# A change to a kernel

A Trainium2 kernel in raw Bass. Each change is traced through the code before it is run; then its result is given, and at the end why.

## The inputs

The reference program's inputs, by name, type and shape:

~~~text
L0_attn_x: float32 [4, 512, 128]
L0_attn_W_in: float32 [128, 128]
L0_attn_b_in: float32 [128]
L0_attn_log_A: float32 [128]
L0_attn_B_vec: float32 [128]
L0_attn_C: float32 [128, 128]
L0_attn_D: float32 [128]
L0_ffn_w_gate: float32 [352, 128]
L0_ffn_w_up: float32 [352, 128]
L0_ffn_w_down: float32 [128, 352]
L1_attn_Wq: float32 [128, 1024]
L1_attn_Wk: float32 [128, 1024]
L1_attn_Wv: float32 [128, 1024]
L1_attn_pre_proj: float32 [16, 16]
L1_attn_post_proj: float32 [16, 16]
L1_attn_mem_k: float32 [16, 16, 64]
L1_attn_mem_v: float32 [16, 16, 64]
L1_attn_Wo: float32 [1024, 128]
L1_attn_bo: float32 [128]
L1_ffn_w12: float32 [8, 256, 128]
L1_ffn_w3: float32 [8, 128, 128]
L1_ffn_shared_w1: float32 [512, 128]
L1_ffn_shared_w2: float32 [512, 128]
L1_ffn_shared_w3: float32 [128, 512]
L1_ffn_router_w: float32 [8, 128]
L1_ffn_expert_bias: float32 [8]
~~~

## The kernel

This version passes the check below. Parts that the changes do not touch are left out, as marked.

~~~python
import concourse.bass as bass
from concourse import mybir
from contextlib import ExitStack
F32 = mybir.dt.float32
I32 = mybir.dt.int32
ALU = mybir.AluOpType
ACT = mybir.ActivationFunctionType
AX = mybir.AxisListType
P = 128
B, T, D = 4, 512, 128
TT = T // P
FI, QB = 352, 16
FCH = [(0, 128), (128, 128), (256, 96)]
H, DH, MEM, TOPK = 16, 64, 16, 64
C = H * DH // P
NE, RH, SH = 8, 128, 4
UNITS = NE + SH
W = MEM + T
NT = [MEM + P * (t + 1) for t in range(TT)]
OFF = [sum(NT[:t]) for t in range(TT)]
STOT = sum(NT)
DOWN = 2.0 ** -64
HIDDEN = -2.0 ** -4
LOW = -3e38
WIN = 16
AIM = TOPK - (WIN + 1) / 2
DEAD = 4.0
SAMPLE = (48, 96)
EPS = 1e-5
def mix_jobs():
    return iter(range(10))
def unit(i):
    return divmod(i, UNITS)
def mixed_layers_kernel(nc, xT, W_in, b_in, log_A, B_vec, Cm, Dv, w_gate, w_up, w_down, WqT, WkT, WvT,
                        pre, post, memkT, memvT, Wo, bo, w12T, w3T, s1T, s2T, s3T, rwT, ebias, steer, outT):
    ctx = ExitStack()
    with ctx:
        def sb(name, shape, dt=F32):
            return ctx.enter_context(nc.sbuf_tensor(name, shape, dt))
        def pb(name, cols):
            return ctx.enter_context(nc.psum_tensor(name, [P, cols], F32))
        names = {}
        def sem(name):
            if name not in names:
                names[name] = ctx.enter_context(nc.semaphore(name))
            return names[name]
        ident = sb("ident", [P, P])
# ... lines 48 to 72 left out
        AT = sb("AT", [P, H, D])
        G = sb("G", [P, H, MEM])
# ... lines 75 to 86 left out
        sq = sb("sq", [P, B, T])
# ... lines 88 to 94 left out
        Y = [sb(f"Y{i}", [P, W]) for i in range(2)]
# ... lines 96 to 98 left out
        Sx = [sb(f"Sx{i}", [P, TT, W]) for i in range(2)]
        Ex = [sb(f"Ex{i}", [P, TT, W]) for i in range(2)]
        h_tok = [x[:, :, :].rearrange("p t n -> p (t n)")[:, 0:TT * FI].rearrange("p (t f) -> p t f", t=TT) for x in Sx + Ex]
        work = sb("work", [P, TT, W])
        qe = work[:, :, :].rearrange("p t n -> p (t n)")[:, 0:TT * FI]
        steer_s = sb("steer_s", [P, 5, TT])
        size = sb("size", [P, TT])
        step_w = sb("step_w", [P, TT])
        nthr = [sb(f"nthr{i}", [P, TT]) for i in range(2)]
        thr = sb("thr", [P, TT])
        delta = sb("delta", [P, TT])
        clip = sb("clip", [P, TT])
        signs = [sb(f"signs{i}", [P, TT]) for i in range(2)]
        unread = [sb(f"unread{i}", [P, STOT], mybir.dt.bfloat16) for i in range(2)]
        over = sb("over", [P, TT])
        pos = sb("pos", [P, TT])
        iota = sb("iota", [P, WIN])
        top = sb("top", [P, TT, WIN])
# ... lines 117 to 119 left out
        missed = sb("missed", [1, TT + 1], I32)
        top_all = sb("top_all", [P, TOPK])
        rmax = sb("rmax", [P, TT])
        nmax = [sb(f"nmax{i}", [P, TT]) for i in range(2)]
        rsum = sb("rsum", [P, TT])
        rinv = [sb(f"rinv{i}", [P, TT]) for i in range(2)]
        rest = sb("rest", [P, W])
        PT = [turned[:, i, :] for i in range(3)]
        RT = B * TT
        score = sb("score", [P, RT, NE])
        sbias = sb("sbias", [P, RT, NE])
        cmpg = Sx[0][:, :, :].rearrange("p t n -> p (t n)")[:, 0:RT * NE * NE].rearrange("p (t a c) -> p t a c", t=RT, a=NE)
        cmpe = Sx[1][:, :, :].rearrange("p t n -> p (t n)")[:, 0:RT * NE * NE].rearrange("p (t a c) -> p t a c", t=RT, a=NE)
# ... lines 133 to 141 left out
        bF = pb("bF", 512)
        bG = pb("bG", 512)
# ... lines 144 to 164 left out
        LOADED = {k: 16 * len(v) for k, v in loads.items()}
        @block.sync
        def _(sp):
            for b in range(B):
                sp.dma_start(xr[:, b, :], xT[b, :, :]).then_inc(sem(f"x_loaded{b}"), 16)
                for key in {0: ("w_small", "w_qk"), 3: ("w_fp4",)}.get(b, ()):
                    for dst, src in loads[key]:
                        sp.dma_start(dst, src).then_inc(sem(key), 16)
            for key in ("w_vo", "w_moe"):
                for dst, src in loads[key]:
                    sp.dma_start(dst, src).then_inc(sem(key), 16)
            for b in range(B):
                sp.wait_ge(sem("out_ready"), b + 1)
                sp.dma_start(outT[b, :, :], xc[:, b, :]).then_inc(sem("stored"), 16)
            sp.wait_ge(sem("stored"), 16 * B)
        @block.tensor
        def _(pe):
            pe.sem_inc(sem("s_done"), 8)
            pe.sem_inc(sem("found_read"), 2)
            pe.sem_inc(sem("pv_done"), 2)
            jobs = mix_jobs()
            def mix(k=1):
                for _ in range(k):
                    j = next(jobs)
                    pe.wait_ge(sem("mix_ready"), C * j + 1)
                    if j:
                        pe.wait_ge(sem("mix_copied"), j)
                    for i in range(1 if j < 9 else 2):
                        for c in range(C):
                            pe.wait_ge(sem("mix_ready"), C * j + c + 1)
                            if j < 8:
                                last = mm(bH[:, :], (wk_s if j < 4 else wv_s)[:, c, :], mixed[:, c, :, :], start=c == 0, stop=c == C - 1)
                            elif j == 8:
                                last = mm(bH[:, 0:H * MEM], wq_s[:, c, :], mixed[:, c, 0:2, :], start=c == 0, stop=c == C - 1)
                            else:
                                last = mm(bH[:, i * P:i * P + P], mixed[:, c, i, :], wo_s[:, c, :], start=c == 0, stop=c == C - 1)
                            if j < 9:
                                last.then_inc(sem("mix_used"), 1)
                    pe.drain().then_inc(sem("mix_done"), 1)
            def means(q, extra=0):
                for b in range(B):
                    if q == 0:
                        pe.wait_ge(sem(f"x_loaded{b}"), 16)
                    else:
                        pe.wait_ge(sem("res_ready"), B * (q - 1) + b + 1)
                    mm(quad[b], mean_w[:, :], xr[:, b, :], start=True, stop=True).then_inc(sem("ln_mean"), 1)
                mix(extra)
                for b in range(B):
                    pe.wait_ge(sem("ln_sq"), B * q + b + 1)
                    if b == 3:
                        pe.wait_ge(sem("ln_std"), B * q + 1)
                    mm(octo[4 + b % 3], mean_w[:, :], sq[:, b, :], start=True, stop=True).then_inc(sem("ln_var"), 1)
            pe.wait_ge(sem("const_ready"), 1)
            means(0)
# ... lines 219 to 251 left out
            def gate_up(b):
                pe.wait_ge(sem("xqT_copied"), b + 1)
                for t in range(TT):
                    i = TT * b + t
                    if i >= 2:
                        pe.wait_ge(sem("h_tok_done"), i - 1)
                    mm(quad[i % 2][:, 0:FI], sq[:, b, t * P:t * P + P], guT[:, 0, :], start=True, stop=True)
                    mm(quad[2 + i % 2][:, 0:FI], sq[:, b, t * P:t * P + P], guT[:, 1, :], start=True, stop=True).then_inc(sem("gu_done"), 1)
# ... lines 260 to 278 left out
            with pe.Fori(0, B) as b:
                pe.wait_ge(sem("xb_ready"), b + 1)
                mm(bH[:, :], zero_w[:, :], xb[:, :], start=True, stop=False)
                def keys(n, ph):
                    g = H * b + n
                    pe.wait_ge(sem("y_staged"), g + 1)
                    at = n if isinstance(n, int) else 3
                    if at == 0:
                        pe.wait_ge(sem("v_copied"), g + 2)
                    elif at < 3:
                        pe.wait_ge(sem("y_copied"), g)
                    else:
                        pe.wait_ge(sem("v_copied"), g)
                    mm(bE[:, :], AT_st[ph][:, :], xb[:, :], start=True, stop=True).then_inc(sem("y_done"), 1)
                def projected(n, ph):
                    g = H * b + n
                    if isinstance(n, int) and n > H - 3:
                        pe.wait_ge(sem("v_copied"), g + 2)
                    else:
                        pe.wait_ge(sem("y_copied"), g + 3)
                    for jt in range(TT):
                        last = mm(bE[:, jt * P:jt * P + P], xb[:, jt * P:jt * P + P], Bw[:, bass.ds(n, 1), :].rearrange("p a d -> p (a d)"), start=True, stop=True)
                    last.then_inc(sem("v_done"), 1)
                def scores(n, ph):
                    g = H * b + n
                    pe.wait_ge(sem("y_copied"), g + 1)
                    pe.wait_ge(sem("s_free"), 4 * g + 4)
                    for t in range(TT):
                        x_t = xb[:, t * P:t * P + P]
                        if t < 2:
                            mm(bA[:, OFF[t]:OFF[t] + NT[t]], x_t, Y[ph][:, 0:NT[t]], start=True, stop=True).then_inc(sem("s_done"), 1)
                        elif t == 2:
                            mm(bB_[:, 0:NT[t]], x_t, Y[ph][:, 0:NT[t]], start=True, stop=True).then_inc(sem("s_done"), 1)
                        else:
                            pe.wait_ge(sem("found_read"), g + 1)
                            mm(bCD[:, 0:512], x_t, Y[ph][:, 0:512], start=True, stop=True)
                            mm(bCD[:, 512:W], x_t, Y[ph][:, 512:W], start=True, stop=True).then_inc(sem("s_done"), 1)
                def values(n, ph):
                    g = H * b + n
                    pe.wait_ge(sem("pn_ready"), g + 1)
                    def turn(bank, col, t, jt):
                        a = MEM + jt * P
                        return nc.tensor.transpose(bank[:, col:col + P], Ex[ph][:, t, a:a + P], ident[:, :])
                    for t in range(TT):
                        last = turn(bF, t * P, t, 0)
                    last.then_inc(sem("pt_done"), 1)
                    for t in range(1, TT):
                        last = turn(bG, (t - 1) * P, t, 1)
                    last.then_inc(sem("pt_done"), 1)
                    pe.wait_ge(sem("v_copied"), g + 3)
                    pe.wait_ge(sem("pt_copied"), 3 * g + 1)
                    mm(bH[:, :], U_st[ph][:, 0, :], PT[0][:, :], start=False, stop=False)
                    turn(bF, 0, 2, 2)
                    turn(bF, P, 3, 2)
                    turn(bF, 2 * P, 3, 3).then_inc(sem("pt_done"), 1)
                    pe.wait_ge(sem("pt_copied"), 3 * g + 2)
                    mm(bH[:, P:T], U_st[ph][:, 1, :], PT[1][:, 0:T - P], start=False, stop=False)
                    pe.wait_ge(sem("pt_copied"), 3 * g + 3)
                    mm(bH[:, 2 * P:T], U_st[ph][:, 2, :], PT[2][:, 0:2 * P], start=False, stop=False)
                    mm(bH[:, 3 * P:T], U_st[ph][:, 3, :], PT[2][:, 2 * P:3 * P], start=False, stop=False).then_inc(sem("pv_done"), 1)
                def found(n):
                    pe.wait_ge(sem("picked"), H * b + n + 1)
                    mm(bCD[0:1, 1024 - TT:1024], mean_w[:, 0:1], hit[:, :], start=True, stop=True).then_inc(sem("found_ready"), 1)
                def step(n, ph):
                    at = n if isinstance(n, int) else 1
                    if at >= 1:
                        values(n - 1, 1 - ph)
                    found(n)
                    if at < H - 2:
                        scores(n + 2, ph)
                    projected(n, ph)
                    if at < H - 3:
                        keys(n + 3, 1 - ph)
                keys(0, 0)
                scores(0, 0)
                keys(1, 1)
                scores(1, 1)
                keys(2, 0)
                step(0, 0)
                with pe.Fori(0, (H - 4) // 2) as k:
                    step(2 * k + 1, 1)
                    step(2 * k + 2, 0)
                for n in range(H - 3, H):
                    step(n, n % 2)
                values(H - 1, 1)
                pe.wait_ge(sem("mem_ready"), H * (b + 1))
                for i in range(2):
                    for t in range(TT):
                        last = nc.tensor.transpose((bF, bG)[i][:, t * P:t * P + P], mem_w[:, t, 8 * i:8 * i + 8, :], ident[:, :])
                    last.then_inc(sem("memT_done"), 1)
                for i in range(2):
# ... lines 370 to 384 left out
            def up(i):
                b, u = unit(i)
                if i >= 2:
                    pe.wait_ge(sem("mo_ready"), i - 1)
                if u < NE:
                    w1, w2 = w12_s[:, u, 0:RH], w12_s[:, u, RH:2 * RH]
                    mm(octo[4 + i % 2], onehot[:, u, :], gT[:, b, :], start=True, stop=True)
                else:
                    j = (u - NE) * P
                    w1, w2 = s1_s[:, j:j + P], s2_s[:, j:j + P]
                mm(quad[i % 2], w1, xn[:, b, :], start=True, stop=True)
                mm(quad[2 + i % 2], w2, xn[:, b, :], start=True, stop=True).then_inc(sem("mo_up"), 1)
            up(0)
            for i in range(B * UNITS):
# ... lines 399 to 408 left out
        def _(act):
# ... lines 410 to 426 left out
            def squares(q, extra=0):
                for b in range(B):
                    act.wait_ge(sem("ln_xc"), B * q + b + 1)
                    nc.scalar.activation(sq[:, b, :], xc[:, b, :], ACT.Square).then_inc(sem("ln_sq"), 1)
                mix_copy(extra)
                for b in range(B):
                    act.wait_ge(sem("ln_var"), B * q + b + 1)
                    nc.scalar.activation(sq[:, b, :], octo[4 + b % 3], ACT.Sqrt, bias=eps_c[:, :]).then_inc(sem("ln_std"), 1)
# ... lines 435 to 453 left out
            for b in range(B):
                act.wait_ge(sem("xqT_done"), b + 1)
                nc.scalar.activation(sq[:, b, :], octo[4 + b % 3], cp).then_inc(sem("xqT_copied"), 1)
            def silus(b):
                for i in range(TT * b, TT * b + TT):
                    act.wait_ge(sem("gu_done"), i + 1)
                    nc.scalar.activation(hsilu[:, i % 2, :], quad[i % 2][:, 0:FI], ACT.Silu).then_inc(sem("hsilu_ready"), 1)
            silus(0)
            for b in range(B):
# ... lines 463 to 465 left out
                for k, (o, n) in enumerate(FCH):
                    act.wait_ge(sem("hqT_done"), 3 * b + k + 1)
                    nc.scalar.activation(hqT[0:n, b % 2, k, :], octo[4 + k][0:n, :], cp).then_inc(sem("hqT_copied"), 1)
            squares(2, 1)
            mix_copy(2)
            with act.Fori(0, B) as b:
                def key_copy(n, ph):
                    act.wait_ge(sem("y_done"), H * b + n + 1)
                    nc.scalar.activation(Y[ph][:, MEM:W], bE[:, :], cp).then_inc(sem("y_copied"), 1)
                def value_copy(n, ph):
                    act.wait_ge(sem("v_done"), H * b + n + 1)
                    nc.scalar.activation(U_st[ph][:, :, :], bE[:, :].rearrange("p (t d) -> p t d", t=TT), cp).then_inc(sem("v_copied"), 1)
                def tally(n, ph, i):
                    g = H * b + n
                    act.wait_ge(sem("nthr_ready"), 2 * g + i + 1)
                    for t in range(TT):
                        act.wait_ge(sem("s_free"), TT * g + t + 5)
                        last = nc.scalar.activation(unread[0][:, OFF[t]:OFF[t] + NT[t]], Sx[ph][:, t, 0:NT[t]], ACT.Sign, bias=nthr[ph][:, t:t + 1],
                                                    accum_out=signs[i][:, t:t + 1])
                    last.then_inc(sem("tallied"), 1)
                def count_over(n):
                    for t in range(TT):
                        act.wait_ge(sem("masked"), TT * (H * b + n) + t + 1)
                        nc.scalar.activation(unread[1][:, OFF[t]:OFF[t] + NT[t]], work[:, t, 0:NT[t]], ACT.Identity,
                                             accum_out=over[:, t:t + 1]).then_inc(sem("over_ready"), 1)
                def weigh(n, ph, tiles):
                    g = H * b + n
                    act.wait_ge(sem("pv_done"), g + 1)
                    act.wait_ge(sem("nmax_ready"), g + 1)
                    for t in tiles:
                        nc.scalar.activation(Ex[ph][:, t, 0:NT[t]], Sx[ph][:, t, 0:NT[t]], ACT.Exp,
                                             bias=nmax[ph][:, t:t + 1], scale=1 / DOWN).then_inc(sem("exp_done"), 1)
                def turned_copies(n):
                    for i, (bank, cols) in enumerate(((bF, T), (bG, T - P), (bF, 3 * P))):
                        act.wait_ge(sem("pt_done"), 3 * (H * b + n) + i + 1)
                        nc.scalar.activation(PT[i][:, 0:cols], bank[:, 0:cols], cp).then_inc(sem("pt_copied"), 1)
                def step(n, ph):
                    at = n if isinstance(n, int) else 1
                    count_over(n)
                    if at >= 1:
                        turned_copies(n - 1)
                    if at < H - 1:
                        tally(n + 1, 1 - ph, 0)
                    weigh(n, ph, (0, 1))
                    if at < H - 1:
                        tally(n + 1, 1 - ph, 1)
                    weigh(n, ph, (2, 3))
                    value_copy(n, ph)
                    if at < H - 3:
                        key_copy(n + 3, 1 - ph)
                key_copy(0, 0)
                key_copy(1, 1)
                tally(0, 0, 0)
                tally(0, 0, 1)
                key_copy(2, 0)
# ... lines 521 to 527 left out
                for i in range(2):
                    act.wait_ge(sem("memT_done"), 2 * b + i + 1)
                    nc.scalar.activation(memT[:, i, :], (bF, bG)[i][:, :], cp).then_inc(sem("memT_copied"), 1)
            squares(3)
            act.wait_ge(sem("route_done"), 1)
            nc.scalar.activation(score[:, :, :], bH[:, 0:RT * NE].rearrange("p (t e) -> p t e", t=RT), ACT.Sigmoid).then_inc(sem("score_ready"), 1)
            for b in range(B):
                act.wait_ge(sem("gT_done"), b + 1)
                nc.scalar.activation(gT[:, b, :], quad[b][0:NE, :], cp).then_inc(sem("gT_copied"), 1)
            for i in range(B * UNITS):
                act.wait_ge(sem("mo_up"), i + 1)
                if i >= 2:
                    act.wait_ge(sem("mo_ready"), i - 1)
                nc.scalar.activation(mo_s[:, i % 2, :], quad[i % 2], ACT.Silu).then_inc(sem("mo_silu"), 1)
        @block.vector
        def _(dve):
            V = nc.vector
            dve.sem_inc(sem("s_free"), 4)
            def quantise(view, n):
                g = n // QB
                blocks = view.rearrange("p (g k) -> p g k", k=QB)
                rows = view.shape[0]
                mx, rc, e = qmax[0:rows, 0:g], qrec[0:rows, 0:g], qe[0:rows, 0:n]
                V.tensor_reduce(mx, blocks, AX.X, ALU.max, apply_absolute_value=True)
                dve.drain()
                V.tensor_scalar(mx, mx, 1.0 / 6.0, 1e-12, ALU.mult, ALU.max)
                dve.drain()
                V.reciprocal(rc, mx)
                dve.drain()
                V.tensor_scalar(rc, rc, 1.0 - 2.0 ** -23, None, ALU.mult)
                dve.drain()
                V.tensor_tensor(blocks, blocks, rc.unsqueeze(2).broadcast_to((rows, g, QB)), ALU.mult)
                dve.drain()
                V.tensor_scalar(e.bitcast(I32), view.bitcast(I32), 0x7F800000, None, ALU.bitwise_and)
                dve.drain()
                V.tensor_scalar(e, e, 1.0, 1.5 * 2.0 ** 22, ALU.max, ALU.mult)
                dve.drain()
                V.tensor_tensor(view, view, e, ALU.add)
                dve.drain()
                V.tensor_tensor(view, view, e, ALU.subtract)
                dve.drain()
                return V.tensor_tensor(blocks, blocks, mx.unsqueeze(2).broadcast_to((rows, g, QB)), ALU.mult)
# ... lines 570 to 574 left out
            def centre(q):
                for b in range(B):
                    dve.wait_ge(sem("ln_mean"), B * q + b + 1)
                    V.tensor_tensor(xc[:, b, :], xr[:, b, :], quad[b], ALU.subtract).then_inc(sem("ln_xc"), 1)
            def scale(q):
                for b in range(B):
                    dve.wait_ge(sem("ln_std"), B * q + b + 1)
                    V.reciprocal(sq[:, b, :], sq[:, b, :])
                    dve.drain()
                    V.tensor_tensor(xn[:, b, :], xc[:, b, :], sq[:, b, :], ALU.mult).then_inc(sem("ln_out"), 1)
            for b in range(B):
                dve.wait_ge(sem(f"x_loaded{b}"), 16)
# ... lines 587 to 606 left out
            for b in range(B):
                dve.wait_ge(sem("y_ssm"), b + 1)
                V.tensor_tensor(xr[:, b, :], xr[:, b, :], octo[4 + b % 3], ALU.add).then_inc(sem("res_ready"), 1)
            centre(1)
            scale(1)
# ... lines 612 to 615 left out
            def down_add(b):
                dve.wait_ge(sem("down_done"), b + 1)
                V.tensor_tensor(xr[:, b, :], xr[:, b, :], bE[:, :], ALU.add).then_inc(sem("res_ready"), 1)
            for b in range(B):
                for t in range(TT):
                    i = TT * b + t
                    dve.wait_ge(sem("hsilu_ready"), i + 1)
                    V.tensor_tensor(h_tok[b][:, t, :], hsilu[:, i % 2, :], quad[2 + i % 2][:, 0:FI], ALU.mult).then_inc(sem("h_tok_done"), 1)
                dve.drain()
                quantise(h_tok[b].rearrange("p t f -> p (t f)"), TT * FI).then_inc(sem("hq_ready"), 1)
# ... lines 626 to 632 left out
            with dve.Fori(0, B) as b:
                V.tensor_copy(xb[:, :].unsqueeze(1), xn[:, bass.ds(b, 1), :]).then_inc(sem("xb_ready"), 1)
                def carried_wait(name, value):
                    dve.wait_ge(sem(name), value)
                    dve.sem_inc(sem("dve_passed"), 1)
                def mask(n, ph, tiles):
                    for t in tiles:
                        x = Sx[ph][:, t, 0:NT[t]]
                        V.scalar_tensor_tensor(work[:, t, 0:NT[t]], x, thr[:, t:t + 1], x, ALU.is_ge, ALU.subtract,
                                               reverse1=True).then_inc(sem("masked"), 1)
                def fetch(n, ph):
                    g = H * b + n
                    carried_wait("nmax_ready", g)
                    for t in range(TT):
                        bank = (bA[:, OFF[t]:OFF[t] + NT[t]] if t < 2 else (bB_ if t == 2 else bCD)[:, 0:NT[t]])
                        if not (isinstance(n, int) and n < 2):
                            carried_wait("kept", TT * (g - 2) + t + 1)
                        if t != 1:
                            carried_wait("s_done", 8 + TT * g + max(t + 1, 2))
                        V.tensor_tensor_reduce(out=Sx[ph][:, t, 0:NT[t]], in0=bank, in1=causal[:, W - NT[t]:W], scale=DOWN, scalar=LOW,
                                               op0=ALU.add, op1=ALU.max, accum_out=rmax[:, t:t + 1]).then_inc(sem("s_free"), 1)
                def measure(n, ph):
                    g = H * b + n
                    dve.wait_ge(sem("s_free"), TT * g + 5)
                    V.tensor_reduce(size[:, 0:1], Sx[ph][:, 0, MEM:MEM + SAMPLE[0]], AX.X, ALU.add, apply_absolute_value=True)
                    dve.wait_ge(sem("s_free"), TT * (g + 2))
                    V.tensor_reduce(size[:, 1:TT], Sx[ph][:, 1:TT, MEM:MEM + SAMPLE[1]], AX.X, ALU.add,
                                    apply_absolute_value=True).then_inc(sem("size_ready"), 1)
                    V.tensor_scalar(nmax[ph][:, :], rmax[:, :], -1 / DOWN, None, ALU.mult).then_inc(sem("nmax_ready"), 1)
                def pick_last(n):
                    g = H * b + n
                    dve.wait_ge(sem("over_ready"), TT * (g + 1))
                    V.tensor_tensor(pos[:, :], over[:, :], steer_s[:, 4, :], ALU.add).then_inc(sem("pos_ready"), 1)
                    carried_wait("masked", TT * (g + 1))
                    V.max(top[:, 0, 0:8], work[:, 0, 0:NT[0]]).then_inc(sem("eight"), 1)
                    dve.wait_ge(sem("pos_ready"), g + 1)
                    V.tensor_tensor(pick[:, :, :], iota[:, :].unsqueeze(1).broadcast_to((P, TT, WIN)),
                                    pos[:, :].unsqueeze(2).broadcast_to((P, TT, WIN)), ALU.is_equal).then_inc(sem("pick_ready"), 1)
                    V.max(top[:, 1, 0:8], work[:, 1, 0:NT[1]]).then_inc(sem("eight"), 1)
                    dve.wait_ge(sem("pick_ready"), g + 1)
                    V.tensor_reduce(hit[:, :], pick[:, :, :], AX.X, ALU.add).then_inc(sem("picked"), 1)
                    for t in range(2, TT):
                        V.max(top[:, t, 0:8], work[:, t, 0:NT[t]]).then_inc(sem("eight"), 1)
                    for t in range(TT):
                        carried_wait("eight", TT * g + t + 1)
                        V.match_replace(work[:, t, 0:NT[t]], top[:, t, 0:8], work[:, t, 0:NT[t]], LOW).then_inc(sem("taken"), 1)
                    dve.wait_ge(sem("found_ready"), g + 1)
                    V.tensor_scalar(missed[:, 0:TT], bCD[0:1, 1024 - TT:1024], -float(P), float(P), ALU.mult, ALU.add).then_inc(sem("found_read"), 1)
                    for t in range(TT):
                        carried_wait("taken", TT * g + t + 1)
                        V.max(top[:, t, 8:16], work[:, t, 0:NT[t]]).then_inc(sem("sixteen"), 1)
                        if t == 0:
                            dve.wait_ge(sem("found_read"), g + 3)
                            V.tensor_reduce(missed[:, TT:TT + 1], missed[:, 0:TT], AX.X, ALU.max).then_inc(sem("missed_ready"), 1)
                def last_kept(n):
                    g = H * b + n
                    dve.wait_ge(sem("sixteen"), TT * (g + 1))
                    V.tensor_tensor(top[:, :, :], pick[:, :, :], top[:, :, :], ALU.mult).then_inc(sem("picked_out"), 1)
                def last_kept_sum(n):
                    dve.wait_ge(sem("picked_out"), H * b + n + 1)
                    V.tensor_reduce(kth[:, :], top[:, :, :], AX.X, ALU.add).then_inc(sem("kth_ready"), 1)
                def redo_missed(n, ph):
                    carried_wait("missed_ready", H * b + n + 1)
                    with dve.If(dve.value_load(missed[0:1, TT:TT + 1]) > 0):
                        dve.drain()
                        for t in range(TT):
                            with dve.If(dve.value_load(missed[0:1, t:t + 1]) > 0):
                                src = Sx[ph][:, t, 0:NT[t]]
                                for r in range(TOPK // 8):
                                    V.max(top_all[:, 8 * r:8 * r + 8], src)
                                    dve.drain()
                                    if r < TOPK // 8 - 1:
                                        V.match_replace(rest[:, 0:NT[t]], top_all[:, 8 * r:8 * r + 8], src, LOW)
                                        dve.drain()
                                        src = rest[:, 0:NT[t]]
                                V.tensor_copy(kth[:, t:t + 1], top_all[:, TOPK - 1:TOPK])
                                dve.drain()
                def keep(n, ph):
                    g = H * b + n
                    dve.wait_ge(sem("kth_ready"), g + 1)
                    for t in range(TT):
                        dve.wait_ge(sem("exp_done"), TT * g + t + 1)
                        V.scalar_tensor_tensor(Ex[ph][:, t, 0:NT[t]], Sx[ph][:, t, 0:NT[t]], kth[:, t:t + 1], Ex[ph][:, t, 0:NT[t]],
                                               ALU.is_ge, ALU.mult, accum_out=rsum[:, t:t + 1]).then_inc(sem("kept"), 1)
                def invert(n, ph):
                    g = H * b + n
                    dve.wait_ge(sem("kept"), TT * (g + 1))
                    V.reciprocal(rinv[ph][:, :], rsum[:, :]).then_inc(sem("p_ready"), 1)
                def step(n, ph):
                    at = n if isinstance(n, int) else 1
                    if at >= 1:
                        last_kept(n - 1)
                    dve.wait_ge(sem("thr_ready"), H * b + n + 1)
                    mask(n, ph, (0,))
                    if at >= 1:
                        last_kept_sum(n - 1)
                    mask(n, ph, (1, 2, 3))
                    if at >= 1:
                        redo_missed(n - 1, 1 - ph)
                        keep(n - 1, 1 - ph)
                    if at < H - 1:
                        fetch(n + 1, 1 - ph)
                    if at >= 1:
                        invert(n - 1, 1 - ph)
                    if at < H - 1:
                        measure(n + 1, 1 - ph)
                    pick_last(n)
                fetch(0, 0)
                measure(0, 0)
                step(0, 0)
                with dve.Fori(0, (H - 4) // 2) as k:
                    step(2 * k + 1, 1)
                    step(2 * k + 2, 0)
# ... lines 746 to 753 left out
                V.scalar_tensor_tensor(xr[:, bass.ds(b, 1), :].rearrange("p a n -> p (a n)"), bH[:, :], vecs[:, 4:5],
                                       xr[:, bass.ds(b, 1), :].rearrange("p a n -> p (a n)"), ALU.add, ALU.add).then_inc(sem("res_ready"), 1)
            centre(3)
            scale(3)
# ... lines 758 to 771 left out
            V.scalar_tensor_tensor(gates[:, :, :].rearrange("p t e -> p (t e)"), rank[:, :, :].rearrange("p t e -> p (t e)"), 2.0,
                                   score[:, :, :].rearrange("p t e -> p (t e)"), ALU.is_lt, ALU.mult).then_inc(sem("gates_ready"), 1)
            def add_out(b):
                dve.wait_ge(sem("mo_down"), UNITS * (b + 1))
                V.tensor_tensor(xc[:, b, :], xr[:, b, :], octo[6 + b % 2], ALU.add).then_inc(sem("out_ready"), 1)
            for i in range(B * UNITS):
                b, u = unit(i)
# ... lines 779 to 790 left out
        def _(pool):
# ... lines 792 to 806 left out
            def pool_wait(name, value):
                pool.wait_ge(sem(name), value)
                pool.sem_inc(sem("pool_passed"), 1)
# ... lines 810 to 827 left out
            with pool.Fori(0, B) as b:
                def stage_keys(n, ph):
                    pool_wait("s_done", TT * (H * b + n) + 4)
                    Gp.tensor_copy(AT_st[ph][:, :].unsqueeze(1), AT[:, bass.ds(n, 1), :])
                    Gp.tensor_copy(Y[ph][:, 0:MEM].unsqueeze(1), G[:, bass.ds(n, 1), :])
                    pool.drain().then_inc(sem("y_staged"), 1)
                def norm(n, ph, tiles):
                    pool_wait("p_ready", H * b + n + 1)
                    for t in tiles:
                        Gp.tensor_tensor(Ex[ph][:, t, 0:NT[t]], Ex[ph][:, t, 0:NT[t]], rinv[ph][:, t:t + 1].broadcast_to((P, NT[t])), ALU.mult)
                def keep_memory(n, ph):
                    Gp.tensor_copy(mem_w[:, :, bass.ds(n, 1), :].rearrange("p t a m -> p t (a m)"), Ex[ph][:, :, 0:MEM])
                    pool.drain().then_inc(sem("mem_ready"), 1)
                def first_threshold(n, ph):
                    pool_wait("size_ready", H * b + n + 1)
                    Gp.tensor_tensor(nthr[ph][:, :], size[:, :], steer_s[:, 0, :], ALU.mult)
                    Gp.tensor_tensor(step_w[:, :], size[:, :], steer_s[:, 1, :], ALU.mult)
                    pool.drain()
                    Gp.tensor_tensor(nthr[ph][:, :], nthr[ph][:, :], steer_s[:, 2, :], ALU.add).then_inc(sem("nthr_ready"), 1)
                def move_threshold(n, ph, i):
                    pool_wait("tallied", 2 * (H * b + n) + i + 1)
                    Gp.tensor_tensor(delta[:, :], signs[i][:, :], steer_s[:, 3, :], ALU.add)
                    pool.drain()
                    if i:
                        Gp.tensor_scalar(clip[:, :], delta[:, :], 2 * DEAD, -2 * DEAD, ALU.min, ALU.max)
                        pool.drain()
                        Gp.tensor_tensor(delta[:, :], delta[:, :], clip[:, :], ALU.subtract)
                        pool.drain()
                    Gp.tensor_tensor(delta[:, :], delta[:, :], step_w[:, :], ALU.mult)
                    pool.drain()
                    Gp.tensor_tensor(nthr[ph][:, :], nthr[ph][:, :], delta[:, :], ALU.subtract)
                    pool.drain()
                    if i:
                        Gp.tensor_scalar(thr[:, :], nthr[ph][:, :], -1.0, None, ALU.mult)
                        pool.drain().then_inc(sem("thr_ready"), 1)
                    else:
                        pool.sem_inc(sem("nthr_ready"), 1)
                def step(n, ph):
                    at = n if isinstance(n, int) else 1
                    if at >= 1:
                        norm(n - 1, 1 - ph, (3, 2))
                    if at < H - 1:
                        first_threshold(n + 1, 1 - ph)
                    if at >= 1:
                        norm(n - 1, 1 - ph, (1, 0))
                        pool.drain().then_inc(sem("pn_ready"), 1)
                    if at < H - 1:
                        move_threshold(n + 1, 1 - ph, 0)
                    if at >= 1:
                        keep_memory(n - 1, 1 - ph)
                    if at < H - 3:
                        stage_keys(n + 3, 1 - ph)
                    if at < H - 1:
                        move_threshold(n + 1, 1 - ph, 1)
                for n in range(3):
                    stage_keys(n, n % 2)
                first_threshold(0, 0)
                move_threshold(0, 0, 0)
                move_threshold(0, 0, 1)
                step(0, 0)
# ... lines 888 to 892 left out
                norm(H - 1, 1, range(TT))
                pool.drain().then_inc(sem("pn_ready"), 1)
                keep_memory(H - 1, 1)
def steering():
# ... lines 897 to 914 left out
def kernel(**inputs):
# ... lines 916 to 919 left out
    def col(x):
        return x.reshape(-1, 1)
    def chunked(w):
        return w.reshape(-1, P, w.shape[1]).transpose(1, 0, 2)
    def by_half(w):
        return w.reshape(C, 2, H).transpose(1, 0, 2)
    def mem(m):
        return m.transpose(0, 2, 1).reshape(C, P, MEM).transpose(1, 0, 2)
# ... lines 928 to 941 left out
    for name, v in arrays.items():
        v = np.ascontiguousarray(v)
        feeds[f"in_{name}"] = v
        args.append(nc.dram_tensor(f"in_{name}", v.shape, mybir.dt.from_np(v.dtype), kind="ExternalInput").ap())
    args.append(nc.dram_tensor("outT", (B, D, T), F32, kind="ExternalOutput").ap())
# ... lines 947 to 950 left out
~~~

## The check

Each version is built for the chip and then run in the instruction-level simulator with its race detector on. The run must end, and the outputs must be finite and agree with the reference within bounds. A version can fail by a data race, a semaphore race, a deadlock, NaN or inf, wrong values, a read of memory that it has not written, or a refusal by the build. The simulator fills memory that was never written with NaN and refuses most reads of bytes that still belong to an earlier tile.

## Change 1, to the kernel above

~~~diff
--- before.py
+++ after.py
@@ -102,10 +102,10 @@
         work = sb("work", [P, TT, W])
         qe = work[:, :, :].rearrange("p t n -> p (t n)")[:, 0:TT * FI]
         steer_s = sb("steer_s", [P, 5, TT])
-        size = sb("size", [P, TT])
+        size = [sb(f"size{i}", [P, TT]) for i in range(2)]
         step_w = sb("step_w", [P, TT])
         nthr = [sb(f"nthr{i}", [P, TT]) for i in range(2)]
-        thr = sb("thr", [P, TT])
+        thr = [sb(f"thr{i}", [P, TT]) for i in range(2)]
         delta = sb("delta", [P, TT])
         clip = sb("clip", [P, TT])
         signs = [sb(f"signs{i}", [P, TT]) for i in range(2)]
@@ -180,7 +180,7 @@
         @block.tensor
         def _(pe):
             pe.sem_inc(sem("s_done"), 8)
-            pe.sem_inc(sem("found_read"), 2)
+            pe.sem_inc(sem("found_read"), 3)
             pe.sem_inc(sem("pv_done"), 2)
             jobs = mix_jobs()
             def mix(k=1):
@@ -313,24 +313,25 @@
                             pe.wait_ge(sem("found_read"), g + 1)
                             mm(bCD[:, 0:512], x_t, Y[ph][:, 0:512], start=True, stop=True)
                             mm(bCD[:, 512:W], x_t, Y[ph][:, 512:W], start=True, stop=True).then_inc(sem("s_done"), 1)
-                def values(n, ph):
-                    g = H * b + n
-                    pe.wait_ge(sem("pn_ready"), g + 1)
-                    def turn(bank, col, t, jt):
-                        a = MEM + jt * P
-                        return nc.tensor.transpose(bank[:, col:col + P], Ex[ph][:, t, a:a + P], ident[:, :])
+                def turn(bank, col, ph, t, jt):
+                    a = MEM + jt * P
+                    return nc.tensor.transpose(bank[:, col:col + P], Ex[ph][:, t, a:a + P], ident[:, :])
+                def turn_weights(n, ph):
+                    pe.wait_ge(sem("pn_ready"), H * b + n + 1)
                     for t in range(TT):
-                        last = turn(bF, t * P, t, 0)
+                        last = turn(bF, t * P, ph, t, 0)
                     last.then_inc(sem("pt_done"), 1)
                     for t in range(1, TT):
-                        last = turn(bG, (t - 1) * P, t, 1)
+                        last = turn(bG, (t - 1) * P, ph, t, 1)
                     last.then_inc(sem("pt_done"), 1)
+                def values(n, ph):
+                    g = H * b + n
                     pe.wait_ge(sem("v_copied"), g + 3)
                     pe.wait_ge(sem("pt_copied"), 3 * g + 1)
+                    turn(bF, 0, ph, 2, 2)
+                    turn(bF, P, ph, 3, 2)
+                    turn(bF, 2 * P, ph, 3, 3).then_inc(sem("pt_done"), 1)
                     mm(bH[:, :], U_st[ph][:, 0, :], PT[0][:, :], start=False, stop=False)
-                    turn(bF, 0, 2, 2)
-                    turn(bF, P, 3, 2)
-                    turn(bF, 2 * P, 3, 3).then_inc(sem("pt_done"), 1)
                     pe.wait_ge(sem("pt_copied"), 3 * g + 2)
                     mm(bH[:, P:T], U_st[ph][:, 1, :], PT[1][:, 0:T - P], start=False, stop=False)
                     pe.wait_ge(sem("pt_copied"), 3 * g + 3)
@@ -341,12 +342,14 @@
                     mm(bCD[0:1, 1024 - TT:1024], mean_w[:, 0:1], hit[:, :], start=True, stop=True).then_inc(sem("found_ready"), 1)
                 def step(n, ph):
                     at = n if isinstance(n, int) else 1
+                    if at < H - 2:
+                        scores(n + 2, ph)
+                    if at >= 1:
+                        turn_weights(n - 1, 1 - ph)
+                    projected(n, ph)
+                    found(n)
                     if at >= 1:
                         values(n - 1, 1 - ph)
-                    found(n)
-                    if at < H - 2:
-                        scores(n + 2, ph)
-                    projected(n, ph)
                     if at < H - 3:
                         keys(n + 3, 1 - ph)
                 keys(0, 0)
@@ -360,6 +363,7 @@
                     step(2 * k + 2, 0)
                 for n in range(H - 3, H):
                     step(n, n % 2)
+                turn_weights(H - 1, 1)
                 values(H - 1, 1)
                 pe.wait_ge(sem("mem_ready"), H * (b + 1))
                 for i in range(2):
@@ -491,26 +495,28 @@
                 def weigh(n, ph, tiles):
                     g = H * b + n
                     act.wait_ge(sem("pv_done"), g + 1)
-                    act.wait_ge(sem("nmax_ready"), g + 1)
+                    act.wait_ge(sem("nmax_ready"), g + 2)
                     for t in tiles:
                         nc.scalar.activation(Ex[ph][:, t, 0:NT[t]], Sx[ph][:, t, 0:NT[t]], ACT.Exp,
                                              bias=nmax[ph][:, t:t + 1], scale=1 / DOWN).then_inc(sem("exp_done"), 1)
-                def turned_copies(n):
-                    for i, (bank, cols) in enumerate(((bF, T), (bG, T - P), (bF, 3 * P))):
+                def turned_copies(n, parts=(0, 1, 2)):
+                    for i in parts:
+                        bank, cols = ((bF, T), (bG, T - P), (bF, 3 * P))[i]
                         act.wait_ge(sem("pt_done"), 3 * (H * b + n) + i + 1)
                         nc.scalar.activation(PT[i][:, 0:cols], bank[:, 0:cols], cp).then_inc(sem("pt_copied"), 1)
                 def step(n, ph):
                     at = n if isinstance(n, int) else 1
-                    count_over(n)
-                    if at >= 1:
-                        turned_copies(n - 1)
                     if at < H - 1:
                         tally(n + 1, 1 - ph, 0)
-                    weigh(n, ph, (0, 1))
+                    count_over(n)
                     if at < H - 1:
                         tally(n + 1, 1 - ph, 1)
-                    weigh(n, ph, (2, 3))
+                    weigh(n, ph, range(TT))
+                    if at >= 1:
+                        turned_copies(n - 1, (0, 1))
                     value_copy(n, ph)
+                    if at >= 1:
+                        turned_copies(n - 1, (2,))
                     if at < H - 3:
                         key_copy(n + 3, 1 - ph)
                 key_copy(0, 0)
@@ -543,6 +549,7 @@
         def _(dve):
             V = nc.vector
             dve.sem_inc(sem("s_free"), 4)
+            dve.sem_inc(sem("nmax_ready"), 1)
             def quantise(view, n):
                 g = n // QB
                 blocks = view.rearrange("p (g k) -> p g k", k=QB)
@@ -638,11 +645,11 @@
                 def mask(n, ph, tiles):
                     for t in tiles:
                         x = Sx[ph][:, t, 0:NT[t]]
-                        V.scalar_tensor_tensor(work[:, t, 0:NT[t]], x, thr[:, t:t + 1], x, ALU.is_ge, ALU.subtract,
+                        V.scalar_tensor_tensor(work[:, t, 0:NT[t]], x, thr[ph][:, t:t + 1], x, ALU.is_ge, ALU.subtract,
                                                reverse1=True).then_inc(sem("masked"), 1)
                 def fetch(n, ph):
                     g = H * b + n
-                    carried_wait("nmax_ready", g)
+                    carried_wait("nmax_ready", g + 1)
                     for t in range(TT):
                         bank = (bA[:, OFF[t]:OFF[t] + NT[t]] if t < 2 else (bB_ if t == 2 else bCD)[:, 0:NT[t]])
                         if not (isinstance(n, int) and n < 2):
@@ -654,36 +661,41 @@
                 def measure(n, ph):
                     g = H * b + n
                     dve.wait_ge(sem("s_free"), TT * g + 5)
-                    V.tensor_reduce(size[:, 0:1], Sx[ph][:, 0, MEM:MEM + SAMPLE[0]], AX.X, ALU.add, apply_absolute_value=True)
+                    V.tensor_reduce(size[ph][:, 0:1], Sx[ph][:, 0, MEM:MEM + SAMPLE[0]], AX.X, ALU.add, apply_absolute_value=True)
                     dve.wait_ge(sem("s_free"), TT * (g + 2))
-                    V.tensor_reduce(size[:, 1:TT], Sx[ph][:, 1:TT, MEM:MEM + SAMPLE[1]], AX.X, ALU.add,
+                    V.tensor_reduce(size[ph][:, 1:TT], Sx[ph][:, 1:TT, MEM:MEM + SAMPLE[1]], AX.X, ALU.add,
                                     apply_absolute_value=True).then_inc(sem("size_ready"), 1)
                     V.tensor_scalar(nmax[ph][:, :], rmax[:, :], -1 / DOWN, None, ALU.mult).then_inc(sem("nmax_ready"), 1)
                 def pick_last(n):
                     g = H * b + n
+                    for t in range(TT):
+                        carried_wait("masked", TT * g + t + 1)
+                        V.max(top[:, t, 0:8], work[:, t, 0:NT[t]]).then_inc(sem("eight"), 1)
+                    def take(t):
+                        carried_wait("eight", TT * g + t + 1)
+                        V.match_replace(work[:, t, 0:NT[t]], top[:, t, 0:8], work[:, t, 0:NT[t]], LOW).then_inc(sem("taken"), 1)
+                    def next_eight(t):
+                        carried_wait("taken", TT * g + t + 1)
+                        V.max(top[:, t, 8:16], work[:, t, 0:NT[t]]).then_inc(sem("sixteen"), 1)
+                    take(0)
+                    take(1)
                     dve.wait_ge(sem("over_ready"), TT * (g + 1))
                     V.tensor_tensor(pos[:, :], over[:, :], steer_s[:, 4, :], ALU.add).then_inc(sem("pos_ready"), 1)
-                    carried_wait("masked", TT * (g + 1))
-                    V.max(top[:, 0, 0:8], work[:, 0, 0:NT[0]]).then_inc(sem("eight"), 1)
+                    next_eight(0)
                     dve.wait_ge(sem("pos_ready"), g + 1)
                     V.tensor_tensor(pick[:, :, :], iota[:, :].unsqueeze(1).broadcast_to((P, TT, WIN)),
                                     pos[:, :].unsqueeze(2).broadcast_to((P, TT, WIN)), ALU.is_equal).then_inc(sem("pick_ready"), 1)
-                    V.max(top[:, 1, 0:8], work[:, 1, 0:NT[1]]).then_inc(sem("eight"), 1)
+                    next_eight(1)
                     dve.wait_ge(sem("pick_ready"), g + 1)
                     V.tensor_reduce(hit[:, :], pick[:, :, :], AX.X, ALU.add).then_inc(sem("picked"), 1)
-                    for t in range(2, TT):
-                        V.max(top[:, t, 0:8], work[:, t, 0:NT[t]]).then_inc(sem("eight"), 1)
-                    for t in range(TT):
-                        carried_wait("eight", TT * g + t + 1)
-                        V.match_replace(work[:, t, 0:NT[t]], top[:, t, 0:8], work[:, t, 0:NT[t]], LOW).then_inc(sem("taken"), 1)
+                    take(2)
+                    take(3)
+                    next_eight(2)
                     dve.wait_ge(sem("found_ready"), g + 1)
                     V.tensor_scalar(missed[:, 0:TT], bCD[0:1, 1024 - TT:1024], -float(P), float(P), ALU.mult, ALU.add).then_inc(sem("found_read"), 1)
-                    for t in range(TT):
-                        carried_wait("taken", TT * g + t + 1)
-                        V.max(top[:, t, 8:16], work[:, t, 0:NT[t]]).then_inc(sem("sixteen"), 1)
-                        if t == 0:
-                            dve.wait_ge(sem("found_read"), g + 3)
-                            V.tensor_reduce(missed[:, TT:TT + 1], missed[:, 0:TT], AX.X, ALU.max).then_inc(sem("missed_ready"), 1)
+                    next_eight(3)
+                    dve.wait_ge(sem("found_read"), g + 4)
+                    V.tensor_reduce(missed[:, TT:TT + 1], missed[:, 0:TT], AX.X, ALU.max).then_inc(sem("missed_ready"), 1)
                 def last_kept(n):
                     g = H * b + n
                     dve.wait_ge(sem("sixteen"), TT * (g + 1))
@@ -722,20 +734,15 @@
                     at = n if isinstance(n, int) else 1
                     if at >= 1:
                         last_kept(n - 1)
-                    dve.wait_ge(sem("thr_ready"), H * b + n + 1)
-                    mask(n, ph, (0,))
-                    if at >= 1:
                         last_kept_sum(n - 1)
-                    mask(n, ph, (1, 2, 3))
-                    if at >= 1:
                         redo_missed(n - 1, 1 - ph)
                         keep(n - 1, 1 - ph)
+                        invert(n - 1, 1 - ph)
                     if at < H - 1:
                         fetch(n + 1, 1 - ph)
-                    if at >= 1:
-                        invert(n - 1, 1 - ph)
-                    if at < H - 1:
                         measure(n + 1, 1 - ph)
+                    dve.wait_ge(sem("thr_ready"), H * b + n + 1)
+                    mask(n, ph, range(TT))
                     pick_last(n)
                 fetch(0, 0)
                 measure(0, 0)
@@ -840,8 +847,8 @@
                     pool.drain().then_inc(sem("mem_ready"), 1)
                 def first_threshold(n, ph):
                     pool_wait("size_ready", H * b + n + 1)
-                    Gp.tensor_tensor(nthr[ph][:, :], size[:, :], steer_s[:, 0, :], ALU.mult)
-                    Gp.tensor_tensor(step_w[:, :], size[:, :], steer_s[:, 1, :], ALU.mult)
+                    Gp.tensor_tensor(nthr[ph][:, :], size[ph][:, :], steer_s[:, 0, :], ALU.mult)
+                    Gp.tensor_tensor(step_w[:, :], size[ph][:, :], steer_s[:, 1, :], ALU.mult)
                     pool.drain()
                     Gp.tensor_tensor(nthr[ph][:, :], nthr[ph][:, :], steer_s[:, 2, :], ALU.add).then_inc(sem("nthr_ready"), 1)
                 def move_threshold(n, ph, i):
@@ -858,7 +865,7 @@
                     Gp.tensor_tensor(nthr[ph][:, :], nthr[ph][:, :], delta[:, :], ALU.subtract)
                     pool.drain()
                     if i:
-                        Gp.tensor_scalar(thr[:, :], nthr[ph][:, :], -1.0, None, ALU.mult)
+                        Gp.tensor_scalar(thr[ph][:, :], nthr[ph][:, :], -1.0, None, ALU.mult)
                         pool.drain().then_inc(sem("thr_ready"), 1)
                     else:
                         pool.sem_inc(sem("nthr_ready"), 1)
@@ -871,13 +878,11 @@
                     if at >= 1:
                         norm(n - 1, 1 - ph, (1, 0))
                         pool.drain().then_inc(sem("pn_ready"), 1)
-                    if at < H - 1:
-                        move_threshold(n + 1, 1 - ph, 0)
-                    if at >= 1:
                         keep_memory(n - 1, 1 - ph)
                     if at < H - 3:
                         stage_keys(n + 3, 1 - ph)
                     if at < H - 1:
+                        move_threshold(n + 1, 1 - ph, 0)
                         move_threshold(n + 1, 1 - ph, 1)
                 for n in range(3):
                     stage_keys(n, n % 2)
~~~

### Trace

1. Hunks in order.
- `size` and `thr` become pairs indexed by `ph`: 4 extra [P, 4] fp32 columns each, 32 bytes per partition.
- PE initial `found_read` increment goes 2 to 3.
- `values` is split: `turn_weights` (bF, bG, `pt_done` twice) and `values` (third turn now before the first bH matmul).
- PE `step` order: scores(n+2), turn_weights(n-1), projected(n), found(n), values(n-1), keys(n+3). A tail call `turn_weights(H-1, 1)` is added.
- ACT: `weigh` waits `nmax_ready` g+2; `turned_copies` takes parts; `step` is tally 0, count_over, tally 1, weigh, copies 0 and 1, value_copy, copy 2, key_copy.
- DVE: initial `nmax_ready` 1; mask reads `thr[ph]`; fetch waits g+1; `size[ph]`; `pick_last` reordered; `found_read` g+4; `step` does all of head n-1, fetch and measure n+1, then mask n.
- Pool: `size[ph]`, `thr[ph]`, `keep_memory` and `stage_keys` before the two moves.

2. Constants. `found_read`: scores(n) waits g+1 before writing bCD. Old initial 2: scores(0) and scores(1) pass, and scores(2) needs 3, one read, found(0) done. Now initial 3: scores(2), g=2, needs 3, which is met at once. PE now runs scores(n+2) before found(n), so bCD columns 0..527 of scores(2) are written before `missed` of head 0 is read from bCD columns 1020..1023. Does scores(3) need 4, one read: found(0) read. The order is consistent: scores(n+2) needs n reads, those of found(0..n-1). The DVE wait `found_read` g+4 equals 3 plus g+1 reads.

3. Does found(n) share a bank with scores? bCD is presumably 1024 columns, two banks; `mm(bCD[:, 512:W])` is in the second bank with start=True, columns 512..527, and found writes 1020..1023 there on partition 0. Scores(n+2) t=3 is on bCD, then DVE fetch(n+2) reads bCD at columns 0..527, while PE may run found(n+1) into that bank. Fetch(n+2) runs in DVE step(n+1), before mask(n+1) and pick_last(n+1), whose `picked` gates found(n+1). So found(n+1) follows fetch(n+2)'s read through DVE order and the semaphore on a later instruction. Found(n) against fetch(n+2): `found_ready` n is awaited in pick_last(n), before step(n+1). Scores(n+2) writes bCD when fetch(n+1) has read it: `s_free` 4g+4 with g = n+2 is 4n+12; initial 4 plus 4(n+2) = 4n+12, fetches 0..n+1. Closed. Found(n-1)'s read must precede scores(n+2)'s second-bank write: scores(n+2) needs `found_read` n+3, reads 0..n-1. Closed. Found clears flags only; scores start=True single matmuls do not accumulate.

4. Can scores(n+2) starve? DVE step(n) does fetch(n+1) before mask(n), giving `s_free` up to 4n+12. `y_copied` n+3 comes from ACT key_copy(n+2), at the end of ACT step(n-1). For n=0 it is the prologue's key_copy(2). No circle so far.

5. Deadlock walk, head 1. PE step(0): scores(2) needs fetch(1), DVE step(0): fetch(1) needs `nmax_ready` 2 (initial 1 plus measure(0)) and `s_done` from scores(1). Then projected(0), n an int 0: waits `y_copied` g+3=3, met by the prologue. found(0) needs `picked`, which needs mask(0), `thr_ready` 1, and `over_ready` from count_over(0). ACT step(0) begins with tally(1,·,0): needs `nthr_ready` 3: Pool step(0) first_threshold(1) after measure(1), done before mask(0) on DVE. Then count_over(0): masked. tally 1 needs `nthr_ready` 4 from move 0. Pool step(0): first_threshold, stage_keys(3) which needs `s_done` 4·3+4=16: 8 initial plus 8, scores(0) and scores(1) done. Closed. weigh(0): `pv_done` 1 with initial 2. `nmax_ready` g+2 = initial 1 plus measures 0 and... g=0 needs 2, measure(0). Closed. value_copy(0) needs `v_done` 1. key_copy(3) needs keys(3): `y_staged` 4.

6. Steady step n on PE: turn_weights(n-1) needs `pn_ready` n: Pool norm(n-1) after DVE invert(n-1), after keep(n-1), needing ACT weigh(n-1). Pool step(n): norm (3,2), first_threshold(n+1) needs `size_ready`, fetch(n+1) needs scores(n+1) done in PE step(n-1). Closed. values(n-1) waits `v_copied` g+3 with g=n-1, so n+2. The original pre-increments are unseen, but formerly values(n-1) ran at the start of PE step n, before projected(n), and value_copy(n-1) was then available. With an initial 2, n+2 is value_copy 0..n-1. If so, U_st[1-ph] holds head n-1, correct. The consumer keys waits `v_copied` g+2 at n+0: key(0) needs 2 at g=0, consistent with initial 2.

7. bE: projected(n) waits `y_copied` n+3, key_copy(n+2) done. keys(n+3) with g=n+3 waits `v_copied` n+3, which with initial 2 is value_copies 0..n. Closed. U_st[ph] overwrite by value_copy(n) against values(n-2), which reads U_st[ph]: ACT weigh(n) waits `pv_done` n+1, initial 2, so values 0..n-2. Closed, ahead of value_copy on ACT.

8. PT and bF. ACT in step(n): copies (0,1) of head n-1, value_copy(n), copy 2. PE: turn_weights(n-1), projected(n), found(n), values(n-1) waits `pt_copied` 3g+1 then turns into bF, read by copy 0: closed. PE turn_weights(n) writes bF over head n-1's third turn: does it wait for copy 2? values(n-1) ended by waiting `pt_copied` 3g+3. Closed; bG by 3g+2. PT overwrite by copy 0 of head n-1 while values(n-2) reads PT: weigh(n) waited `pv_done` for values(n-2). Closed; the tail: turned_copies(H-1) is in left-out lines, and needs `pv_done` or `pt_done` of turn_weights(H-1), which follow values(H-2) on PE in order. `pt_done` rides on a transpose after those matmuls, and the Trainium skill says MATMULs complete in program order.

9. Does copy 2 after value_copy circle? value_copy(n) needs projected(n), before values on PE. Copy 2 needs the third turn, which needs `v_copied` n+2 (head n-1 copied) and copy 0. Closed. found(n) precedes values(n-1): `picked` needs `over_ready` n, count_over(n), early in ACT step(n). DVE pick_last(n) needs nothing from values. Closed.

10. Ex reuse: weigh(n) writes Ex[ph], last read by transposes of head n-2 (`pv_done`) and by keep_memory(n-2) on Pool. In Pool step(n-1), keep_memory(n-2) comes before move_threshold(n), whose `nthr_ready`, reached through tally(n,·), or `tallied`→`thr_ready`→masked→count_over(n), orders it. Previously it sat after move 0 and before move 1. ACT tally(n,·,1) waits `nthr_ready` 2n+2, incremented after a drain following keep_memory's drain. Closed.

11. `work` reuse: mask(n) overwrites `work` of pick_last(n-1), the same DVE. Mask(n) tile t follows next_eight(n-1), whose completion is awaited by last_kept (`sixteen`). ACT count_over(n-1) read is covered by `over_ready`. `over` is written by count_over(n) after masked, after pos(n-1) was awaited. `top`: last_kept writes it, last_kept_sum waits `kth_ready`; then max(n) writes `top` after keep's `kth_ready` wait. Closed. `hit`: rewritten at n after `found_ready` n-1. `pos` and `pick`: pick rewritten after `picked_out` n-1 awaited. take(1) and next_eight(0) wait `taken`; `next_eight(3)` does not order `missed`, but `found_read` does. `missed` rewritten at n after redo(n-1) value loads on the same engine.

12. `rmax`: fetch(n+1) waits `nmax_ready` n+2, initial 1 plus measures 0..n. Closed. `nmax[ph]` rewritten by measure(n+1) into 1-ph, read by weigh(n-1): `exp_done` waited in keep(n-1). `nmax_ready` now is incremented by DVE both initially and on measures; the initial one is in DVE order first. weigh(n) needs n+2, measure(n). Closed. `rsum`: invert(n-1) waits `kept`; keep(n) later follows through `p_ready`? Keep(n) writes rsum while invert(n-1) read it, both on DVE with many waited instructions between them. `kth` likewise.

13. Sx[1-ph] rewritten by fetch(n+1): its readers are measure(n-1) (`nmax_ready`), keep(n-1) (`kept`), redo_missed(n-1) (its drains), count via work, tally(n-1), weigh(n-1) through `exp_done`, mask(n-1) through masked. Closed. `step_w`: first_threshold(n+1) writes after move(n,1), a drain. `thr[1-ph]` written by Pool for n+1 while mask(n) reads `thr[ph]`; writing `thr[ph]` for n+2 follows `size_ready` n+2, after mask(n). `size[ph]` measure(n+2) against first_threshold(n): `thr_ready` n awaited. The `size_ready` increment sits on the second reduce; the first one's completion is covered by DVE in-order completion, as unchanged. `unread[0]`, `signs[i]`: tally(n+1) rewrites signs[0] read by move(n,0); tally(n+1,0) waits `nthr_ready` 2n+3, after Pool's earlier drain. Closed. `delta` and `clip` keep their drains.

14. Semaphore race: does `found_read` with two incrementers let a wait be met differently? PE's 3 come first on PE; waits g+1 on PE are after them. DVE waits g+4 after `found_ready`. `carried_wait` and `dve_passed` move with their helpers. Loop wrap: scores(0) of batch b+1 needs `found_read` 16(b+1)+1, initial 3 already ahead; its read of the last found(H-1) is then not awaited by this wait. scores(0) at g=16 needs 17, so 14 reads. scores(1) needs 15. Could scores(0) write bCD while DVE reads `missed` for found(14) or found(15)? PE first passes values(H-1), which needs `pn_ready` after keep(15), which is after pick_last(15)'s `found_read` wait. Closed.

15. Left-out tail lines on ACT, DVE (746 to 753) and Pool (888 to 892) fit the old helpers: ACT's tail presumably calls `turned_copies(H - 1)` with default parts. On PE, values(H-1) needs `pt_copied` 3g+1, then issues turn 3; default order 0, 1, 2 serves that. DVE's tail runs the same last_kept to invert calls.

16. Weighing: no fault found. The riskiest new access is scores(n+2) writing bCD ahead of found(n); it is closed by `found_read` g+1 with three initial counts, by fetch's place before pick_last, and by `s_free`. Residual risk lies in the wait-order checks on moved waits. The forecast is that the version passes.

Verdict before the run: it passes the check (chance of passing: 77 in 100).

### Result

The version failed with a data race.

~~~text
RaceCondition: Single-core race (core 0)
WRITE(work) without proper synchronization with prior op READ(work) which is Activation instruction #96, but this WRITE is only synchronized with Activation instructions through #90.
Prior Instruction I-1527 : ACT Activation wait:S[masked]>=R[Activation_tmp_1524] out=[dt.bfloat16@unread1_set:[[1344, 128], [1, 144]], dt.float32@over_set:[[4, 128], [1, 1]]] in=[dt.float32@work_set:[[2112, 128], [1, 144]], 0, 1, 0] func=ActivationFunctionType.Identity  update:S[over_ready]++1
Current Instruction I-2683 : DVE MatchReplace out=[dt.float32@work_set:[[2112, 128], [1, 144]]] in=[dt.float32@top_set:[[64, 128], [1, 8]], dt.float32@work_set:[[2112, 128], [1, 144]]] imm_value=-3e+38  update:S[taken]++1
~~~

## Trying a fix

Step 11 has the pair of accesses, but says that `count_over` is covered by `over_ready`. That is true for the next `mask`, but not for every write to `work`. The message names another write: `match_replace`, in place on tile 0 of `work` (144 columns, `NT[0]`), against the ACT read that `count_over` makes with `ACT.Identity`, its #96. Change 1 put `take(0)` and `take(1)` ahead of the `over_ready` wait in `pick_last`. Their only waits are on `masked` and `eight`, both DVE counts. For head 0, #90 fits the last Sign of `tally(0, 0, 1)`, known through `thr_ready`; #91 is `key_copy(2, 0)`, #92 to #95 are `tally(1, 1, 0)`, and #96 is tile 0 of `count_over(0)`. Tile 1 has the same slip. `take` has to await its own tile's count, `TT * g + t + 1`. Moving the full wait up would also serve, but would hold tile 0 for all four counts.

~~~diff
--- before.py
+++ after.py
@@ -673,4 +673,5 @@
                         V.max(top[:, t, 0:8], work[:, t, 0:NT[t]]).then_inc(sem("eight"), 1)
                     def take(t):
+                        dve.wait_ge(sem("over_ready"), TT * g + t + 1)
                         carried_wait("eight", TT * g + t + 1)
                         V.match_replace(work[:, t, 0:NT[t]], top[:, t, 0:8], work[:, t, 0:NT[t]], LOW).then_inc(sem("taken"), 1)
~~~

ACT raises `over_ready` once per tile in order, so each `take` now follows the read of its tile, and later increments follow the counted ones. No circle appears: `count_over(n)` needs `masked`, and before it `tally(n + 1, ...)` needs `measure(n + 1)`, all earlier on DVE. The waits in `take(2)` and `take(3)` are already met. The remaining risk is a second fault behind this one, in the moved waits or the left-out tails; it seems smaller than the gain. Chance of passing: 84 in 100.

The patched version passed the check.

The pass confirms the missing order, and the patch cures the race: each `match_replace` follows ACT's read of its tile. It was not run on a chip. The try's "Step 11 has the pair of accesses" is too generous: step 11 has the read by `count_over`, but sets it against the next head's `mask`, not against `match_replace`. `take(0)` and `take(1)` no longer overlap that read; in `take(2)` and `take(3)` the wait is redundant. The cause's #92 to #96 assume that left-out ACT lines hold `step(0, 0)`. The forecast's "all earlier on DVE" omits `nthr_ready`, which `tally` awaits from Pool.

## Why change 1 failed

A wait on one engine's own counts says nothing of another engine that started from the same count, unless the counting engine had first waited for the other one, directly or through a chain of waits. `masked` releases ACT's read and DVE's `V.max` alike, and in `pick_last` only `over_ready` says that the read is over.

In the passing kernel the wait `dve.wait_ge(sem("over_ready"), TT * (g + 1))` opened `pick_last`, before every `match_replace`.

A chip would be exposed too: the Trainium skill's overview says unsynced concurrent access to the same memory is a real hazard. LOW, -3e38, entering the accumulated `over` would spoil `pos` and `pick`. The damage depends on timing; not run.

The trace in hindsight. Step 11 checked `work` only between heads, and never the write inside the same `pick_last`. It also misnames two waits: `take(1)` waits `eight`, not `taken`, and `last_kept_sum` waits `picked_out`, not `kth_ready`. The diff shows the slip: the `over_ready` wait is a context line, with `take(0)` and `take(1)` added above it and the removed `match_replace` below it.

Step 16's "no fault found" and its forecast fall with step 11, and the fault was not in the access that it calls the riskiest.

Step 13 closes the first `size` reduce by "DVE in-order completion". The stale reads on the Trainium skill's VectorE page are same-engine reads with no semaphore; here Pool waits for the increment on the second reduce, which the passing kernel and the patched version also rely on.

Step 3's "Found clears flags only" holds for the score columns; as the same step says, `found` also writes data on partition 0 at columns 1020 to 1023.

To carry over. When a change moves a write ahead of a semaphore wait, list every access to those bytes by another engine that may still be running, and check that a wait, direct or through a chain of waits, still orders the write after that access has completed.
